# A change to a kernel

A Trainium2 kernel in Tile. Each change is traced through the code before it is run; then its result is given, and at the end why.

## The kernel

This version passes the check below.

~~~python
from contextlib import ExitStack
import concourse.bass as bass
import concourse.tile as tile
from concourse import mybir
from concourse.masks import make_identity
from concourse._compat import with_exitstack
F32 = mybir.dt.float32
F32R = mybir.dt.float32r
AF = mybir.ActivationFunctionType
ALU = mybir.AluOpType
AX = mybir.AxisListType
ET = mybir.EngineType
PSUM = bass.MemoryType.PSUM
DRAM = bass.MemoryType.DRAM
P = 128
LN_EPS = 1e-5
RMS_EPS = 1e-6
LAMBDA_INIT = 0.8
@with_exitstack
def attention_phase(ctx, tc, consts, x, w_qkv, wo, lq1, lq2, lk1, lk2, norm_w, x1_dram, dpool):
    nc = tc.nc
    B, S, E = x.shape
    H, HD = norm_w.shape
    KC = E // P
    NS = S // P
    NHP = H // 2
    HS = S // 2
    SCALE = float(HD) ** -0.5
    ident, neg_half = consts
    wpool = ctx.enter_context(tc.tile_pool(name="a_w", bufs=1))
    wqk = wpool.tile([P, KC, 2 * E], F32, name="wqk")
    wv = wpool.tile([P, KC, E], F32, name="wv")
    wo_sb = wpool.tile([P, KC, E], F32, name="wo_sb")
    nw = wpool.tile([P, NHP, 2, 2, HD], F32, name="nw")
    nlam = wpool.tile([P, 1], F32, name="nlam")
    ones = wpool.tile([P, HD], F32, name="ones")
    nc.gpsimd.memset(ones, 1.0)
    one2 = wpool.tile([P, P], F32R, name="one2")
    nms = [wpool.tile([P, HS], F32R, name=f"nms{i}") for i in range(3)]
    for t in (one2, *nms):
        nc.gpsimd.memset(t.bitcast(F32), 0.0)
    for sm in range(2):
        nc.gpsimd.memset(one2[64 * sm : 64 * sm + 2, :].bitcast(F32), 1.0)
    wsrc = w_qkv.rearrange("(kc p) n -> p kc n", p=P)
    nc.sync.dma_start(wqk, wsrc[:, :, : 2 * E])
    with tc.tile_pool(name="a_stage", bufs=1) as stage:
        lam_in = stage.tile([P, 4, HD], F32, name="lam_in")
        for i, src in enumerate((lq1, lq2, lk1, lk2)):
            nc.sync.dma_start(lam_in[:, i, :], src.partition_broadcast(P))
        lam_pr = stage.tile([P, 2, HD], F32, name="lam_pr")
        nc.vector.tensor_mul(lam_pr, lam_in[:, 0:2, :], lam_in[:, 2:4, :])
        lam_s = stage.tile([P, 2], F32, name="lam_s")
        nc.vector.tensor_reduce(lam_s, lam_pr, AX.X, ALU.add)
        lam_e = stage.tile([P, 2], F32, name="lam_e")
        nc.scalar.activation(lam_e, lam_s, AF.Exp)
        nc.vector.tensor_sub(nlam, lam_e[:, 1:2], lam_e[:, 0:1])
        nc.vector.tensor_scalar_add(nlam, nlam, -LAMBDA_INIT)
        nw_in = stage.tile([P, NHP, 2, HD], F32, name="nw_in")
        nc.sync.dma_start(
            nw_in.rearrange("p a h d -> p (a h d)"),
            norm_w.rearrange("h d -> (h d)").partition_broadcast(P),
        )
        for sh in range(2):
            nc.vector.tensor_scalar_mul(nw[:, :, :, sh, :], nw_in, 1.0 - LAMBDA_INIT)
    nc.sync.dma_start(wv, wsrc[:, :, 2 * E :])
    nc.sync.dma_start(wo_sb, wo.rearrange("(kc p) n -> p kc n", p=P))
    p_x = ctx.enter_context(tc.tile_pool(name="a_x", bufs=2))
    p_hT = ctx.enter_context(tc.tile_pool(name="a_hT", bufs=1))
    p_v = ctx.enter_context(tc.tile_pool(name="a_v", bufs=2))
    p_pc = ctx.enter_context(tc.tile_pool(name="a_pc", bufs=3))
    p_tk = ctx.enter_context(tc.tile_pool(name="a_tk", bufs=4))
    p_tq = ctx.enter_context(tc.tile_pool(name="a_tq", bufs=5))
    p_e = ctx.enter_context(tc.tile_pool(name="a_e", bufs=6))
    p_o = ctx.enter_context(tc.tile_pool(name="a_o", bufs=2))
    p_s = ctx.enter_context(tc.tile_pool(name="a_s", bufs=4))
    p_y = ctx.enter_context(tc.tile_pool(name="a_y", bufs=1))
    ps_mx = ctx.enter_context(tc.tile_pool(name="a_ps_mx", bufs=3, space=PSUM))
    ps_1 = ctx.enter_context(tc.tile_pool(name="a_ps_1", bufs=4, space=PSUM))
    ps_acc = ctx.enter_context(tc.tile_pool(name="a_ps_acc", bufs=1, space=PSUM))
    hT_of, v_of, qk_of, og_of = {}, {}, {}, {}
    def one_bank():
        return ps_1.tile([P, 512], F32, tag="one", name="one")
    def begin_batch(b):
        hT_of[b] = p_hT.tile([P, KC, S], F32, tag="hT", name="hT")
        v_of[b] = p_v.tile([P, NS, E], F32, tag="v", name="v")
        qk_of[b] = dpool.tile([2, E, 4, S], F32, tag="qk", name="qk", bufs=2)
    def norm_tile(b, t):
        xs = p_x.tile([P, E], F32, tag="x", name="xs")
        nc.sync.dma_start(xs, x[b, t * P : (t + 1) * P])
        bs = p_s.tile([P, 6], F32, tag="bs", name="bs")
        mv = p_s.tile([P, 2], F32, tag="mv", name="mv")
        nc.vector.bn_stats(bs, xs)
        nc.vector.bn_aggr(mv, bs)
        rs = p_s.tile([P, 1], F32, tag="rs", name="rs")
        nc.gpsimd.tensor_scalar(rs, mv[:, 1:2], LN_EPS, 1.0, ALU.add, ALU.mult)
        nc.gpsimd.tensor_tensor(rs, rs, neg_half[:, 0:1], ALU.pow)
        nc.vector.tensor_scalar(xs, xs, mv[:, 0:1], rs, ALU.subtract, ALU.mult)
        return xs
    def turn_tile(b, t, xs):
        tr = one_bank()
        for kc in range(KC):
            nc.tensor.transpose(tr[:, kc * P : (kc + 1) * P], xs[:, kc * P : (kc + 1) * P], ident)
        return lambda: nc.scalar.copy(
            hT_of[b][:, :, t * P : (t + 1) * P], tr.rearrange("p (k t) -> p k t", k=KC)
        )
    def value_tile(b, c):
        pv = one_bank()
        for kc in range(KC):
            nc.tensor.matmul(
                pv, hT_of[b][:, kc, c * P : (c + 1) * P], wv[:, kc, :],
                start=(kc == 0), stop=(kc == KC - 1),
            )
        return lambda: nc.scalar.copy(v_of[b][:, c, :], pv)
    def project(b, which, blk, half):
        ps = one_bank()
        c0 = which * E + blk * P
        tok = slice(half * HS, half * HS + HS)
        for kc in range(KC):
            nc.tensor.matmul(
                ps, wqk[:, kc, c0 : c0 + P], hT_of[b][:, kc, tok],
                start=(kc == 0), stop=(kc == KC - 1),
            )
        def post():
            by = SCALE if which == 0 else 1.0
            pc = p_pc.tile([P, 2, HS], F32R, tag="pc", name="pc")
            nc.scalar.activation(pc[:, 0, :], ps, AF.Copy, scale=by)
            nc.vector.scalar_tensor_tensor(
                pc[:, 1, :], ps, by, pc[:, 0, :].bitcast(F32), ALU.mult, ALU.subtract
            )
            dst = qk_of[b][which, blk * P : (blk + 1) * P, :, tok]
            for i in range(2):
                four = dst[:, i::2, :] if which == 0 else dst[:, 2 * i : 2 * i + 2, :]
                nc.sync.dma_start(four, pc.bitcast(F32))
        return post
    tk_of, tq_of = {}, {}
    def stack(b, which, h):
        return qk_of[b][which, h * HD : (h + 1) * HD].rearrange("r i t -> (r i) t")
    def load_keys(g):
        tk_of[g] = p_tk.tile([P, S], F32R, tag="tk", name="tk")
        nc.sync.dma_start(tk_of[g].bitcast(F32), stack(g // H, 1, g % H))
    def load_queries(u):
        b, h = divmod(u // 2, H)
        cols = slice((u % 2) * HS, (u % 2) * HS + HS)
        tq_of[u] = p_tq.tile([P, HS], F32R, tag="tq", name="tq")
        nc.sync.dma_start(tq_of[u].bitcast(F32), stack(b, 0, h)[:, cols])
    nm_of, mt_of = {}, {}
    def max_scores(u, i):
        c, kh = divmod(i, 2)
        if i == 0:
            nm_of[u] = p_s.tile([P, 2, 2, 4], F32, tag="nm", name="nm", bufs=2)
        mx = [ps_mx.tile([P, 512], F32, tag="mx", name="mx") for _ in range(2)]
        for sm in range(2):
            rows = slice(64 * sm, 64 * sm + 64)
            nc.tensor.matmul(
                mx[sm], tq_of[u][rows, c * P : (c + 1) * P],
                tk_of[u // 2][rows, kh * 512 : kh * 512 + 512], start=True, stop=True,
            )
        def post():
            for sm in range(2):
                nc.vector.tensor_reduce(
                    nm_of[u][:, kh, sm, c : c + 1], mx[sm], AX.X, ALU.max, negate=True
                )
            if i == 7:
                nm = nm_of[u]
                nc.vector.tensor_tensor(nm[:, 0], nm[:, 0], nm[:, 1], ALU.min)
        return post
    def max_turn(u):
        nm = nm_of.pop(u)
        tr = one_bank()
        nc.tensor.transpose(tr[0:8, 0:P], nm[:, 0].rearrange("p s c -> p (s c)"), ident)
        def post():
            mt = p_s.tile([8, 2, P], F32R, tag="mt", name="mt", bufs=2)
            nc.vector.tensor_copy(mt[:, 0, :], tr[0:8, 0:P])
            nc.vector.tensor_sub(mt[:, 1, :], tr[0:8, 0:P], mt[:, 0, :].bitcast(F32))
            md = dpool.tile([2, 4, 2, P], F32, tag="md", name="md", bufs=4)
            nc.sync.dma_start(md.rearrange("s c a t -> (s c) a t"), mt.bitcast(F32))
            for sm in range(2):
                nc.sync.dma_start(
                    nms[u % 3][64 * sm : 64 * sm + 2].bitcast(F32)
                    .rearrange("a (c t) -> a c t", c=4),
                    md[sm].rearrange("c a t -> a c t"),
                )
        return post
    e_of, acc_of, avs_of = {}, {}, {}
    def exp_scores(u, kc):
        e = p_e.tile([P, 2, HS], F32, tag="e", name="e")
        st = [one_bank() for _ in range(2)]
        for w, m, cols in (
            (one2, nms[u % 3], slice(0, P)),
            (tk_of[u // 2], tq_of[u], slice(kc * P, (kc + 1) * P)),
        ):
            for sm in range(2):
                rows = slice(64 * sm, 64 * sm + 64)
                nc.tensor.matmul(
                    st[sm], w[rows, cols], m[rows, :], start=(w is one2), stop=(w is not one2)
                )
        for sm in range(2):
            nc.scalar.activation(e[:, sm, :], st[sm], AF.Exp)
        e_of[u, kc] = e
    def values(u, kc):
        b, h = divmod(u // 2, H)
        if kc == 0:
            acc_of[u] = ps_acc.tile([P, HS], F32, tag="acc", name="acc")
        acc, e = acc_of[u], e_of.pop((u, kc))
        v = v_of[b][:, kc, h * HD : (h + 1) * HD]
        for g, (w, sm) in enumerate(((v, 0), (v, 1), (ones, 0), (ones, 1))):
            nc.tensor.matmul(
                acc[32 * g : 32 * g + 32, :], w, e[:, sm, :],
                start=(kc == 0), stop=(kc == NS - 1),
            )
    def evict(u):
        avs = p_s.tile([P, HS], F32, tag="avs", name="avs", bufs=2)
        nc.scalar.copy(avs, acc_of.pop(u))
        avs_of[u] = avs
    def heads_out(u):
        avs = avs_of.pop(u)
        to = one_bank()
        for c in range(4):
            nc.tensor.transpose(to[:, c * P : (c + 1) * P], avs[:, c * P : (c + 1) * P], ident)
        def post():
            parts = to.rearrange("p (c s d) -> p c s d", c=4, s=4)
            rc = p_s.tile([P, 4, 2, 1], F32, tag="rc", name="rc")
            nc.vector.reciprocal(rc, parts[:, :, 2:4, 0:1])
            nc.vector.tensor_scalar_mul(rc[:, :, 1, :], rc[:, :, 1, :], nlam)
            o12 = p_s.tile([P, 4, 2, HD], F32, tag="o12", name="o12", bufs=2)
            nc.vector.tensor_mul(o12, parts[:, :, 0:2, :], rc.to_broadcast([P, 4, 2, HD]))
            n = u // 4
            if u % 8 == 0:
                og_of[n // 2] = p_o.tile([P, 2, 4, P], F32, tag="og", name="og")
            col = (u % 4) * HD
            nc.gpsimd.tensor_add(
                og_of[n // 2][:, n % 2, :, col : col + HD], o12[:, :, 0, :], o12[:, :, 1, :]
            )
        return post
    def rms_norm(m):
        og = og_of[m]
        flat = og.rearrange("p n c r -> p (n c r)")
        sq = p_y.tile([P, 2 * 4 * P], F32, tag="sq", name="sq")
        nc.gpsimd.tensor_mul(sq, flat, flat)
        ss = p_s.tile([P, 32], F32, tag="ss", name="ss")
        nc.vector.tensor_reduce(ss, sq.rearrange("p (g d) -> p g d", d=HD), AX.X, ALU.add)
        nc.gpsimd.tensor_scalar(ss, ss, 1.0 / HD, RMS_EPS, ALU.mult, ALU.add)
        nc.gpsimd.tensor_tensor(ss, ss, neg_half, ALU.pow)
        og_g = flat.rearrange("p (g d) -> p g d", d=HD)
        nc.gpsimd.tensor_mul(
            og_g, og_g, ss.rearrange("p (g o) -> p g o", o=1).to_broadcast([P, 32, HD])
        )
        for i in range(2):
            hp = (2 * m + i) % NHP
            nc.gpsimd.tensor_mul(
                og[:, i], og[:, i],
                nw[:, hp : hp + 1].rearrange("p a h s d -> p a (h s d)").to_broadcast([P, 4, P]),
            )
    def output_rows(n):
        b, hp = divmod(n, NHP)
        xr = p_y.tile([P, E], F32, tag="xr", name="xr")
        rows = x[b].rearrange("(d r) e -> r d e", d=HD)
        for r in range(4):
            nc.sync.dma_start(xr[32 * r : 32 * r + 32, :], rows[4 * hp + r])
        py = one_bank()
        for c in range(KC):
            nc.tensor.matmul(
                py, og_of[n // 2][:, n % 2, c, :], wo_sb[:, c, :],
                start=(c == 0), stop=(c == KC - 1),
            )
        def post():
            y = p_y.tile([P, E], F32, tag="y", name="y")
            nc.vector.tensor_add(y, py, xr)
            nc.sync.dma_start(x1_dram[n], y)
        return post
    def prepare(b):
        tiles = {}
        def norm(t):
            tiles[t] = norm_tile(b, t)
        def turn(t):
            return turn_tile(b, t, tiles.pop(t))
        def turn_and_norm(t):
            post = turn(t)
            if t + 2 < NS:
                norm(t + 2)
            return post
        def start():
            begin_batch(b)
            norm(0)
            norm(1)
        steps = [start]
        steps += [lambda t=t: turn_and_norm(t) for t in range(NS)]
        for blk in range(E // P):
            for which in range(2):
                for half in range(2):
                    steps.append(lambda w=which, k=blk, f=half: project(b, w, k, f))
            steps += [lambda c=c: value_tile(b, c) for c in (2 * blk, 2 * blk + 1)]
        return steps
    AHEAD = 16
    NU = B * H * 2
    def whole(step):
        post = step()
        if post:
            post()
    for step in prepare(0):
        whole(step)
    load_keys(0)
    load_queries(0)
    fill, due = [], []
    done = None
    with tc.manual_schedule(engines={ET.PE, ET.Activation, ET.DVE, ET.Pool}):
        for s in range(-AHEAD, NS * NU + 8, 2):
            u, kc = divmod(s, NS)
            um, im = divmod(s + AHEAD, NS)
            if done is not None:
                evict(done)
                done = None
            if um < NU:
                if im == 0 and um + 1 < NU:
                    if um % 2 == 1:
                        load_keys(um // 2 + 1)
                    load_queries(um + 1)
                max_scores(um, im)()
            if 0 <= u < NU:
                if u % (2 * H) == 0 and kc == 0:
                    fill = prepare(u // (2 * H) + 1) if u + 2 * H < NU else []
                exp_scores(u, kc)
                exp_scores(u, kc + 1)
            reduce = max_scores(um, im + 1) if um < NU else None
            if im == 0 and 0 < um <= NU:
                whole(lambda: max_turn(um - 1))
            if kc == 4 and u >= 1:
                whole(lambda: heads_out(u - 1))
                if u % 8 == 0:
                    m = u // 8 - 1
                    due += [lambda m=m: rms_norm(m), lambda: None]
                    due += [lambda n=2 * m + i: output_rows(n) for i in range(2)]
            if reduce:
                reduce()
            post = None
            if kc == 6 and due:
                post = due.pop(0)()
            elif fill and kc in (2, 6):
                post = fill.pop(0)()
            if 2 <= s < NS * NU + 2:
                uv, kv = divmod(s - 2, NS)
                values(uv, kv)
                values(uv, kv + 1)
                if kv == NS - 2:
                    done = uv
            if post:
                post()
        for step in due:
            whole(step)
@with_exitstack
def ffn_phase(ctx, tc, consts, x1_dram, fast_b, w_fc, w_proj, u, v, gate, out):
    nc = tc.nc
    B, S, E = out.shape
    HID, R = u.shape
    KC = E // P
    NJ = HID // P
    NB = HID // 512
    ident, neg_half = consts
    wpool = ctx.enter_context(tc.tile_pool(name="f_w", bufs=1))
    wfc = wpool.tile([P, KC, HID], F32R, name="wfc")
    wpr = wpool.tile([P, NJ, E], F32R, name="wpr")
    us = wpool.tile([P, HID], F32R, name="us")
    m1h = wpool.tile([P, KC, P], F32R, name="m1h")
    m1l = wpool.tile([P, KC, P], F32R, name="m1l")
    s_fc = wpool.tile([P, NJ], F32, name="s_fc")
    s_pr = wpool.tile([P, E], F32, name="s_pr")
    ts = [wpool.tile([P, 512], F32R, name=f"ts{i}") for i in range(2)]
    for t in (*ts, m1h, m1l):
        nc.gpsimd.memset(t.bitcast(F32), 0.0)
    ps_y = ctx.enter_context(tc.tile_pool(name="f_ps_y", bufs=4, space=PSUM))
    ps_f = ctx.enter_context(tc.tile_pool(name="f_ps_f", bufs=2, space=PSUM))
    ps_t = ctx.enter_context(tc.tile_pool(name="f_ps_t", bufs=2, space=PSUM))
    p_x = ctx.enter_context(tc.tile_pool(name="f_x", bufs=2))
    p_h = ctx.enter_context(tc.tile_pool(name="f_h", bufs=2))
    p_hT = ctx.enter_context(tc.tile_pool(name="f_hT", bufs=2))
    p_r = ctx.enter_context(tc.tile_pool(name="f_r", bufs=3))
    p_s = ctx.enter_context(tc.tile_pool(name="f_s", bufs=2))
    p_o = ctx.enter_context(tc.tile_pool(name="f_o", bufs=3))
    def split(hi, lo, src):
        nc.scalar.copy(hi, src)
        nc.vector.tensor_sub(lo, src, hi.bitcast(F32))
    def ternary(pool, w, width, scale):
        sc = pool.tile([P, 2], F32, tag="sc", name="sc")
        nc.vector.tensor_reduce(scale, w, AX.X, ALU.add, apply_absolute_value=True)
        nc.vector.tensor_scalar(scale, scale, 1.0 / width, 1e-5, ALU.mult, ALU.max)
        nc.vector.tensor_scalar_mul(sc[:, 0:1], scale, 0.5)
        nc.vector.tensor_scalar_mul(sc[:, 1:2], scale, -0.5)
        t = pool.tile([P, width], F32, tag="t", name="t")
        nc.vector.tensor_scalar(t, w, sc[:, 1:2], None, ALU.is_lt)
        nc.vector.scalar_tensor_tensor(t, w, sc[:, 0:1], t, ALU.is_gt, ALU.subtract)
        return t
    with (
        tc.tile_pool(name="f_const", bufs=1) as const,
        tc.tile_pool(name="f_stage", bufs=2) as stage,
    ):
        fb_sb = const.tile([R, R], F32, name="fb_sb")
        nc.sync.dma_start(fb_sb, fast_b)
        v_sb = const.tile([R, E], F32, name="v_sb")
        nc.sync.dma_start(v_sb, v)
        g_sb = const.tile([P, 1], F32, name="g_sb")
        nc.sync.dma_start(g_sb, gate.partition_broadcast(P))
        u_sb = const.tile([P, NJ, R], F32, name="u_sb")
        nc.sync.dma_start(u_sb, u.rearrange("(j p) r -> p j r", p=P))
        for j in range(NJ):
            w = stage.tile([P, E], F32, tag="wf", name="wf")
            nc.sync.dma_start(w, w_fc[j * P : (j + 1) * P, :])
            t = ternary(stage, w, E, s_fc[:, j : j + 1])
            tr = ps_t.tile([P, KC, P], F32, tag="tr", name="tr")
            for kc in range(KC):
                nc.tensor.transpose(tr[:, kc, :], t[:, kc * P : (kc + 1) * P], ident)
            nc.scalar.copy(wfc[:, :, j * P : (j + 1) * P], tr)
        rs_fc = const.tile([P, NJ], F32, name="rs_fc")
        nc.vector.reciprocal(rs_fc, s_fc)
        nc.vector.tensor_scalar_mul(rs_fc, rs_fc, g_sb)
        nc.vector.tensor_mul(
            u_sb, u_sb, rs_fc.rearrange("p (j o) -> p j o", o=1).to_broadcast([P, NJ, R])
        )
        uh = const.tile([P, NJ, R], F32R, name="uh")
        nc.vector.tensor_copy(uh, u_sb)
        ur = const.tile([P, NJ, P], F32, name="ur")
        nc.gpsimd.memset(ur, 0.0)
        for i in range(2):
            nc.vector.tensor_copy(ur[:, :, 32 * i : 32 * i + R], uh.bitcast(F32))
            nc.vector.tensor_sub(ur[:, :, 32 * i + R : 32 * i + 2 * R], u_sb, uh.bitcast(F32))
        for jj in range(NJ // 4):
            tr = ps_t.tile([P, 4, P], F32, tag="tr", name="tr")
            for a in range(4):
                nc.tensor.transpose(tr[:, a, :], ur[:, 4 * jj + a, :], ident)
            nc.scalar.copy(us[:, jj * 512 : (jj + 1) * 512], tr.rearrange("p a h -> p (a h)"))
        fbT = const.tile([R, R], F32, name="fbT")
        pf = ps_t.tile([P, 512], F32, tag="tr", name="pf")
        nc.tensor.matmul(pf[0:R, 0:R], fb_sb, ident[0:R, 0:R], start=True, stop=True)
        nc.vector.tensor_copy(fbT, pf[0:R, 0:R])
        pm = ps_t.tile([P, KC, R], F32, tag="tr", name="pm")
        for kc in range(KC):
            nc.tensor.matmul(
                pm[:, kc, :], v_sb[:, kc * P : (kc + 1) * P], fbT, start=True, stop=True
            )
        m1 = const.tile([P, KC, 4, R], F32, name="m1")
        for i in range(4):
            nc.vector.tensor_copy(m1[:, :, i, :], pm)
        m1f = m1.rearrange("p k a r -> p k (a r)")
        nc.vector.tensor_copy(m1h[:, :, 0 : 4 * R], m1f)
        nc.vector.tensor_sub(m1l[:, :, 0 : 4 * R], m1f, m1h[:, :, 0 : 4 * R].bitcast(F32))
    with tc.tile_pool(name="f_stage2", bufs=2) as stage:
        sc4 = stage.tile([P, KC], F32, name="sc4")
        for i in range(KC):
            w = stage.tile([P, HID], F32, tag="wp", name="wp")
            nc.sync.dma_start(w, w_proj[i * P : (i + 1) * P, :])
            t = ternary(stage, w, HID, sc4[:, i : i + 1])
            for jj in range(NJ // 4):
                tr = ps_t.tile([P, 4, P], F32, tag="tr", name="tr")
                for a in range(4):
                    j = 4 * jj + a
                    nc.tensor.transpose(tr[:, a, :], t[:, j * P : (j + 1) * P], ident)
                nc.scalar.copy(wpr[:, 4 * jj : 4 * jj + 4, i * P : (i + 1) * P], tr)
            scb = stage.tile([P, P], F32, tag="scb", name="scb")
            nc.vector.tensor_copy(scb, sc4[:, i : i + 1].to_broadcast([P, P]))
            pb = ps_t.tile([P, 512], F32, tag="tr", name="pb")
            nc.tensor.matmul(pb[:, 0:P], scb, ident, start=True, stop=True)
            nc.scalar.copy(s_pr[:, i * P : (i + 1) * P], pb[:, 0:P])
    NG = B * S // 512
    x_of, hT_of, ts_of = {}, {}, {}
    def norm(g):
        xs = p_x.tile([P, 4, E], F32, tag="x", name="xs")
        nc.sync.dma_start(xs, x1_dram[4 * g : 4 * g + 4].rearrange("n p e -> p n e"))
        hTh = p_hT.tile([P, KC, 512], F32R, tag="hTh", name="hTh")
        hTl = p_hT.tile([P, KC, 512], F32R, tag="hTl", name="hTl")
        mv = p_s.tile([P, 4, 2], F32, tag="mv", name="mv")
        for i in range(4):
            bs = p_s.tile([P, 6], F32, tag="bs", name="bs")
            nc.vector.bn_stats(bs, xs[:, i, :])
            nc.vector.bn_aggr(mv[:, i, :], bs)
        rs = p_s.tile([P, 4], F32, tag="rs", name="rs")
        nc.gpsimd.tensor_scalar(rs, mv[:, :, 1], LN_EPS, 1.0, ALU.add, ALU.mult)
        nc.gpsimd.tensor_tensor(rs, rs, neg_half[:, 0:4], ALU.pow)
        for i in range(4):
            h = p_h.tile([P, E], F32, tag="h", name="h")
            nc.vector.tensor_scalar(
                h, xs[:, i, :], mv[:, i, 0:1], rs[:, i : i + 1], ALU.subtract, ALU.mult
            )
            tr = ps_t.tile([P, KC, P], F32, tag="tr", name="tr")
            for kc in range(KC):
                nc.tensor.transpose(tr[:, kc, :], h[:, kc * P : (kc + 1) * P], ident)
            cols = slice(i * P, (i + 1) * P)
            split(hTh[:, :, cols], hTl[:, :, cols], tr)
        x_of[g], hT_of[g] = xs, (hTh, hTl)
    def low_rank(g):
        pt = ps_t.tile([P, 512], F32, tag="tr", name="pt")
        n = 0
        for kc in range(KC):
            for m in (m1h, m1l):
                for hT in hT_of[g]:
                    nc.tensor.matmul(
                        pt, m[:, kc, :], hT[:, kc, :], start=(n == 0), stop=(n == 4 * KC - 1)
                    )
                    n += 1
        t = ts[g % 2]
        nc.scalar.copy(t[0:32, :], pt[0:32, :])
        th = p_r.tile([64, 512], F32R, tag="th", name="th")
        nc.scalar.copy(th[32:64, :], pt[32:64, :])
        nc.vector.tensor_sub(t[32:64, :], pt[32:64, :], th[32:64, :].bitcast(F32))
        ts_of[g] = t
    def hidden(g, j):
        pf = ps_f.tile([P, 512], F32, tag="f", name="pf")
        cols = slice(j * P, (j + 1) * P)
        for kc in range(KC):
            for i, hT in enumerate(hT_of[g]):
                nc.tensor.matmul(
                    pf, wfc[:, kc, cols], hT[:, kc, :], start=(kc == 0 and i == 0), stop=False
                )
        nc.tensor.matmul(pf, us[:, cols], ts_of[g], start=False, stop=True)
        r = p_r.tile([P, 512], F32, tag="r", name="r")
        nc.scalar.activation(r, pf, AF.Relu, scale=s_fc[:, j : j + 1])
        r2 = p_r.tile([P, 512], F32, tag="r2", name="r2")
        nc.gpsimd.tensor_mul(r2, r, r)
        r2h = p_r.tile([P, 512], F32R, tag="r2h", name="r2h")
        r2l = p_r.tile([P, 512], F32R, tag="r2l", name="r2l")
        nc.vector.tensor_copy(r2h, r2)
        nc.vector.tensor_sub(r2l, r2, r2h.bitcast(F32))
        return r2h, r2l
    def contract(ys, j, r2s):
        for i in range(4):
            for k, r2 in enumerate(r2s):
                nc.tensor.matmul(
                    ys[i], r2[:, i * P : (i + 1) * P], wpr[:, j, :],
                    start=(j == 0 and k == 0), stop=(j == NJ - 1 and k == 1),
                )
    norm(0)
    low_rank(0)
    for g in range(NG):
        ys = [ps_y.tile([P, E], F32, tag="y", name="y") for _ in range(4)]
        pending = []
        for j in range(NJ):
            pending.append((j, hidden(g, j)))
            if len(pending) > 2:
                contract(ys, *pending.pop(0))
            if j == NJ // 2 and g + 1 < NG:
                norm(g + 1)
        if g + 1 < NG:
            low_rank(g + 1)
        for p in pending:
            contract(ys, *p)
        xs = x_of.pop(g)
        for i in range(4):
            b, hp = divmod(4 * g + i, 8)
            o = p_o.tile([P, E], F32, tag="o", name="o")
            nc.vector.tensor_mul(o, ys[i], s_pr)
            nc.gpsimd.tensor_add(o, o, xs[:, i, :])
            rows = out[b].rearrange("(d r) e -> r d e", d=32)
            for r in range(4):
                nc.gpsimd.dma_start(rows[4 * hp + r], o[32 * r : 32 * r + 32, :])
@with_exitstack
def block_kernel(
    ctx: ExitStack, tc: tile.TileContext, x, w_qkv, wo, lq1, lq2, lk1, lk2, norm_w,
    fast_b, w_fc, w_proj, u, v, gate, out,
):
    nc = tc.nc
    B, S, E = x.shape
    cpool = ctx.enter_context(tc.tile_pool(name="consts", bufs=1))
    dpool = ctx.enter_context(tc.tile_pool(name="scratch", bufs=1, space=DRAM))
    ident = cpool.tile([P, P], F32, name="ident")
    make_identity(nc, ident)
    neg_half = cpool.tile([P, 32], F32, name="neg_half")
    nc.gpsimd.memset(neg_half, -0.5)
    consts = (ident, neg_half)
    x1_dram = dpool.tile([B * S // P, P, E], F32, name="x1_dram")
    attention_phase(tc, consts, x, w_qkv, wo, lq1, lq2, lk1, lk2, norm_w, x1_dram, dpool)
    ffn_phase(tc, consts, x1_dram, fast_b, w_fc, w_proj, u, v, gate, out)
_INS = [
    "L0_attn_x", "L0_attn_w_qkv", "L0_attn_wo", "L0_attn_lambda_q1", "L0_attn_lambda_q2",
    "L0_attn_lambda_k1", "L0_attn_lambda_k2", "L0_attn_norm_w", "L0_ffn_fast_b",
    "L0_ffn_w_fc", "L0_ffn_w_proj", "L0_ffn_u", "L0_ffn_v", "L0_ffn_gate",
]
def kernel(**inputs):
    import numpy as np
    import concourse.bacc as bacc
    from concourse.bass_utils import run_bass_kernel_spmd
    nc = bacc.Bacc("TRN2", target_bir_lowering=False, num_devices=1)
    arrays, args = {}, []
    for name in _INS:
        a = np.ascontiguousarray(inputs[name])
        arrays[f"in_{name}"] = a
        args.append(
            nc.dram_tensor(f"in_{name}", a.shape, mybir.dt.from_np(a.dtype), kind="ExternalInput").ap()
        )
    out = nc.dram_tensor("out_0", arrays["in_L0_attn_x"].shape, F32, kind="ExternalOutput").ap()
    with tile.TileContext(nc) as tc:
        block_kernel(tc, *args, out)
    r = run_bass_kernel_spmd(nc, [arrays], core_ids=[0])
    return r.results[0]["out_0"]
~~~

## The check

Each version is built for the chip and then run in the instruction-level simulator with its race detector on. The run must end, and the outputs must be finite and agree with the reference within bounds. A version can fail by a data race, a semaphore race, a deadlock, NaN or inf, wrong values, a read of memory that it has not written, or a refusal by the build. The simulator fills memory that was never written with NaN and refuses most reads of bytes that still belong to an earlier tile. Tile gives a tile its slot at its first write; tiles of one tag take their slots in the order in which the code first writes them, while other ready work may be reordered; a deadlock over slots is found when the kernel is built. The race detector takes semaphore waits and drains, with what follows from them, as order. Queue order serves between TensorE's matmuls and transposes, except in the row-tile case below; on another engine it does not order a compute instruction's write after an earlier compute instruction's read, whatever the distance. It also counts as data races, when nothing orders them, two engines on one PSUM bank and 32-partition quadrant, reads included; two matmuls from different row tiles of one tiling mode into one bank and quadrant; and two Pool instructions in which different Q7 cores both read or both write the same 16 partitions, the cores being counted from each operand's start partition. A wait on an engine's compute instruction covers its earlier compute instructions. Most reads of SBUF or PSUM bytes last written under another tensor's name are refused, padding included.

## Change 1, to the kernel above

~~~diff
--- before.py
+++ after.py
@@ -64,14 +64,15 @@
             nc.vector.tensor_scalar_mul(nw[:, :, :, sh, :], nw_in, 1.0 - LAMBDA_INIT)
     nc.sync.dma_start(wv, wsrc[:, :, 2 * E :])
     nc.sync.dma_start(wo_sb, wo.rearrange("(kc p) n -> p kc n", p=P))
-    p_x = ctx.enter_context(tc.tile_pool(name="a_x", bufs=2))
+    p_x = ctx.enter_context(tc.tile_pool(name="a_x", bufs=3))
     p_hT = ctx.enter_context(tc.tile_pool(name="a_hT", bufs=1))
     p_v = ctx.enter_context(tc.tile_pool(name="a_v", bufs=2))
-    p_pc = ctx.enter_context(tc.tile_pool(name="a_pc", bufs=3))
-    p_tk = ctx.enter_context(tc.tile_pool(name="a_tk", bufs=4))
+    p_pc = ctx.enter_context(tc.tile_pool(name="a_pc", bufs=2))
+    p_tk = ctx.enter_context(tc.tile_pool(name="a_tk", bufs=3))
     p_tq = ctx.enter_context(tc.tile_pool(name="a_tq", bufs=5))
-    p_e = ctx.enter_context(tc.tile_pool(name="a_e", bufs=6))
-    p_o = ctx.enter_context(tc.tile_pool(name="a_o", bufs=2))
+    p_e = ctx.enter_context(tc.tile_pool(name="a_e", bufs=5))
+    p_es = ctx.enter_context(tc.tile_pool(name="a_es", bufs=2))
+    p_o = ctx.enter_context(tc.tile_pool(name="a_o", bufs=3))
     p_s = ctx.enter_context(tc.tile_pool(name="a_s", bufs=4))
     p_y = ctx.enter_context(tc.tile_pool(name="a_y", bufs=1))
     ps_mx = ctx.enter_context(tc.tile_pool(name="a_ps_mx", bufs=3, space=PSUM))
@@ -84,7 +85,7 @@
         hT_of[b] = p_hT.tile([P, KC, S], F32, tag="hT", name="hT")
         v_of[b] = p_v.tile([P, NS, E], F32, tag="v", name="v")
         qk_of[b] = dpool.tile([2, E, 4, S], F32, tag="qk", name="qk", bufs=2)
-    def norm_tile(b, t):
+    def norm_stats(b, t):
         xs = p_x.tile([P, E], F32, tag="x", name="xs")
         nc.sync.dma_start(xs, x[b, t * P : (t + 1) * P])
         bs = p_s.tile([P, 6], F32, tag="bs", name="bs")
@@ -94,6 +95,8 @@
         rs = p_s.tile([P, 1], F32, tag="rs", name="rs")
         nc.gpsimd.tensor_scalar(rs, mv[:, 1:2], LN_EPS, 1.0, ALU.add, ALU.mult)
         nc.gpsimd.tensor_tensor(rs, rs, neg_half[:, 0:1], ALU.pow)
+        return xs, mv, rs
+    def norm_apply(xs, mv, rs):
         nc.vector.tensor_scalar(xs, xs, mv[:, 0:1], rs, ALU.subtract, ALU.mult)
         return xs
     def turn_tile(b, t, xs):
@@ -181,9 +184,11 @@
                     md[sm].rearrange("c a t -> a c t"),
                 )
         return post
-    e_of, acc_of, avs_of = {}, {}, {}
+    e_of, es_of, acc_of, avs_of = {}, {}, {}, {}
     def exp_scores(u, kc):
-        e = p_e.tile([P, 2, HS], F32, tag="e", name="e")
+        if kc % 2 == 0:
+            e_of[u, kc // 2] = p_e.tile([P, 2, 2, HS], F32, tag="e", name="e")
+        e = e_of[u, kc // 2]
         st = [one_bank() for _ in range(2)]
         for w, m, cols in (
             (one2, nms[u % 3], slice(0, P)),
@@ -195,62 +200,92 @@
                     st[sm], w[rows, cols], m[rows, :], start=(w is one2), stop=(w is not one2)
                 )
         for sm in range(2):
-            nc.scalar.activation(e[:, sm, :], st[sm], AF.Exp)
-        e_of[u, kc] = e
+            nc.scalar.activation(e[:, kc % 2, sm, :], st[sm], AF.Exp)
+    def add_up(u, kc):
+        e = e_of[u, kc // 2]
+        if kc == 2:
+            es_of[u] = p_es.tile([P, 2, 2, HS], F32, tag="es", name="es")
+            nc.gpsimd.tensor_add(es_of[u], e_of[u, 0], e)
+        elif kc > 2:
+            nc.gpsimd.tensor_add(es_of[u], es_of[u], e)
+    def quarters(out, w, e, start, stop):
+        for g in range(4):
+            nc.tensor.matmul(
+                out[32 * g : 32 * g + 32, :], w,
+                e[:, g // 2, (g % 2) * (HS // 2) : (g % 2 + 1) * (HS // 2)],
+                start=start, stop=stop,
+            )
     def values(u, kc):
         b, h = divmod(u // 2, H)
         if kc == 0:
-            acc_of[u] = ps_acc.tile([P, HS], F32, tag="acc", name="acc")
-        acc, e = acc_of[u], e_of.pop((u, kc))
-        v = v_of[b][:, kc, h * HD : (h + 1) * HD]
-        for g, (w, sm) in enumerate(((v, 0), (v, 1), (ones, 0), (ones, 1))):
-            nc.tensor.matmul(
-                acc[32 * g : 32 * g + 32, :], w, e[:, sm, :],
-                start=(kc == 0), stop=(kc == NS - 1),
-            )
+            acc_of[u] = ps_acc.tile([P, HS // 2], F32, tag="acc", name="acc")
+        quarters(
+            acc_of[u], v_of[b][:, kc, h * HD : (h + 1) * HD], e_of[u, kc // 2][:, kc % 2],
+            kc == 0, kc == NS - 1,
+        )
     def evict(u):
-        avs = p_s.tile([P, HS], F32, tag="avs", name="avs", bufs=2)
-        nc.scalar.copy(avs, acc_of.pop(u))
-        avs_of[u] = avs
+        avs_of[u] = p_s.tile([P, 2, HS // 2], F32, tag="avs", name="avs", bufs=3)
+        nc.scalar.copy(avs_of[u][:, 0, :], acc_of.pop(u))
+    def fold(u):
+        es = es_of[u]
+        nc.vector.tensor_add(es[:, 0], es[:, 0], es[:, 1])
+    def sums(u):
+        ps = one_bank()
+        quarters(ps[:, 0 : HS // 2], ones, es_of.pop(u)[:, 0], True, True)
+        return lambda: nc.scalar.copy(avs_of[u][:, 1, :], ps[:, 0 : HS // 2])
     def heads_out(u):
         avs = avs_of.pop(u)
         to = one_bank()
-        for c in range(4):
-            nc.tensor.transpose(to[:, c * P : (c + 1) * P], avs[:, c * P : (c + 1) * P], ident)
+        for i in range(2):
+            for c in range(2):
+                nc.tensor.transpose(
+                    to[:, (2 * i + c) * P : (2 * i + c + 1) * P],
+                    avs[:, i, c * P : (c + 1) * P], ident,
+                )
         def post():
-            parts = to.rearrange("p (c s d) -> p c s d", c=4, s=4)
-            rc = p_s.tile([P, 4, 2, 1], F32, tag="rc", name="rc")
-            nc.vector.reciprocal(rc, parts[:, :, 2:4, 0:1])
-            nc.vector.tensor_scalar_mul(rc[:, :, 1, :], rc[:, :, 1, :], nlam)
-            o12 = p_s.tile([P, 4, 2, HD], F32, tag="o12", name="o12", bufs=2)
-            nc.vector.tensor_mul(o12, parts[:, :, 0:2, :], rc.to_broadcast([P, 4, 2, HD]))
+            parts = to.rearrange("p (i c s a d) -> p i s c a d", i=2, c=2, s=2, a=2)
+            rc = p_s.tile([P, 2, 2, 2], F32, tag="rc", name="rc")
+            for sm in range(2):
+                nc.vector.reciprocal(rc[:, sm], parts[:, 1, sm, :, :, 0])
+            nc.vector.tensor_scalar_mul(rc[:, 1], rc[:, 1], nlam)
+            o12 = p_s.tile([P, 2, 2, 2, HD], F32, tag="o12", name="o12", bufs=2)
+            for sm in range(2):
+                nc.vector.tensor_mul(
+                    o12[:, sm], parts[:, 0, sm],
+                    rc[:, sm].rearrange("p c (a o) -> p c a o", o=1)
+                    .to_broadcast([P, 2, 2, HD]),
+                )
             n = u // 4
-            if u % 8 == 0:
-                og_of[n // 2] = p_o.tile([P, 2, 4, P], F32, tag="og", name="og")
+            if u % 4 == 0:
+                og_of[n] = p_o.tile([P, 4, P], F32, tag="og", name="og")
             col = (u % 4) * HD
+            og = og_of[n][:, :, col : col + HD]
             nc.gpsimd.tensor_add(
-                og_of[n // 2][:, n % 2, :, col : col + HD], o12[:, :, 0, :], o12[:, :, 1, :]
+                og.rearrange("p (a c) d -> p c a d", a=2), o12[:, 0], o12[:, 1]
             )
         return post
-    def rms_norm(m):
-        og = og_of[m]
-        flat = og.rearrange("p n c r -> p (n c r)")
-        sq = p_y.tile([P, 2 * 4 * P], F32, tag="sq", name="sq")
-        nc.gpsimd.tensor_mul(sq, flat, flat)
-        ss = p_s.tile([P, 32], F32, tag="ss", name="ss")
-        nc.vector.tensor_reduce(ss, sq.rearrange("p (g d) -> p g d", d=HD), AX.X, ALU.add)
+    sq_of, ss_of = {}, {}
+    def rms_squares(n):
+        sq_of[n] = p_y.tile([P, 4, P], F32, tag="sq", name="sq")
+        nc.gpsimd.tensor_mul(sq_of[n], og_of[n], og_of[n])
+    def rms_sums(n):
+        ss_of[n] = p_s.tile([P, 16], F32, tag="ss", name="ss")
+        nc.vector.tensor_reduce(
+            ss_of[n], sq_of.pop(n).rearrange("p c (g d) -> p (c g) d", d=HD), AX.X, ALU.add
+        )
+    def rms_apply(n):
+        og, ss = og_of[n], ss_of.pop(n)
         nc.gpsimd.tensor_scalar(ss, ss, 1.0 / HD, RMS_EPS, ALU.mult, ALU.add)
-        nc.gpsimd.tensor_tensor(ss, ss, neg_half, ALU.pow)
-        og_g = flat.rearrange("p (g d) -> p g d", d=HD)
+        nc.gpsimd.tensor_tensor(ss, ss, neg_half[:, 0:16], ALU.pow)
+        og_g = og.rearrange("p c (g d) -> p (c g) d", d=HD)
         nc.gpsimd.tensor_mul(
-            og_g, og_g, ss.rearrange("p (g o) -> p g o", o=1).to_broadcast([P, 32, HD])
-        )
-        for i in range(2):
-            hp = (2 * m + i) % NHP
-            nc.gpsimd.tensor_mul(
-                og[:, i], og[:, i],
-                nw[:, hp : hp + 1].rearrange("p a h s d -> p a (h s d)").to_broadcast([P, 4, P]),
-            )
+            og_g, og_g, ss.rearrange("p (g o) -> p g o", o=1).to_broadcast([P, 16, HD])
+        )
+        hp = n % NHP
+        nc.gpsimd.tensor_mul(
+            og, og,
+            nw[:, hp : hp + 1].rearrange("p a h s d -> p a (h s d)").to_broadcast([P, 4, P]),
+        )
     def output_rows(n):
         b, hp = divmod(n, NHP)
         xr = p_y.tile([P, E], F32, tag="xr", name="xr")
@@ -260,7 +295,7 @@
         py = one_bank()
         for c in range(KC):
             nc.tensor.matmul(
-                py, og_of[n // 2][:, n % 2, c, :], wo_sb[:, c, :],
+                py, og_of[n][:, c, :], wo_sb[:, c, :],
                 start=(c == 0), stop=(c == KC - 1),
             )
         def post():
@@ -269,22 +304,18 @@
             nc.sync.dma_start(x1_dram[n], y)
         return post
     def prepare(b):
-        tiles = {}
-        def norm(t):
-            tiles[t] = norm_tile(b, t)
-        def turn(t):
-            return turn_tile(b, t, tiles.pop(t))
-        def turn_and_norm(t):
-            post = turn(t)
-            if t + 2 < NS:
-                norm(t + 2)
-            return post
+        stats, tiles = {}, {}
         def start():
             begin_batch(b)
-            norm(0)
-            norm(1)
-        steps = [start]
-        steps += [lambda t=t: turn_and_norm(t) for t in range(NS)]
+            stats[0] = norm_stats(b, 0)
+        def advance(t):
+            post = turn_tile(b, t, tiles.pop(t)) if t >= 0 else None
+            if t + 1 < NS:
+                tiles[t + 1] = norm_apply(*stats.pop(t + 1))
+            if t + 2 < NS:
+                stats[t + 2] = norm_stats(b, t + 2)
+            return post
+        steps = [start] + [lambda t=t: advance(t) for t in range(-1, NS)]
         for blk in range(E // P):
             for which in range(2):
                 for half in range(2):
@@ -304,7 +335,7 @@
     fill, due = [], []
     done = None
     with tc.manual_schedule(engines={ET.PE, ET.Activation, ET.DVE, ET.Pool}):
-        for s in range(-AHEAD, NS * NU + 8, 2):
+        for s in range(-AHEAD, NS * (NU + 2) + 2, 2):
             u, kc = divmod(s, NS)
             um, im = divmod(s + AHEAD, NS)
             if done is not None:
@@ -316,35 +347,44 @@
                         load_keys(um // 2 + 1)
                     load_queries(um + 1)
                 max_scores(um, im)()
+            if kc == 2 and 1 <= u <= NU:
+                fold(u - 1)
             if 0 <= u < NU:
                 if u % (2 * H) == 0 and kc == 0:
                     fill = prepare(u // (2 * H) + 1) if u + 2 * H < NU else []
                 exp_scores(u, kc)
                 exp_scores(u, kc + 1)
+                add_up(u, kc)
             reduce = max_scores(um, im + 1) if um < NU else None
-            if im == 0 and 0 < um <= NU:
-                whole(lambda: max_turn(um - 1))
-            if kc == 4 and u >= 1:
-                whole(lambda: heads_out(u - 1))
-                if u % 8 == 0:
-                    m = u // 8 - 1
-                    due += [lambda m=m: rms_norm(m), lambda: None]
-                    due += [lambda n=2 * m + i: output_rows(n) for i in range(2)]
+            post = None
+            if kc == 0:
+                if 0 < um <= NU:
+                    whole(lambda: max_turn(um - 1))
+                if 2 <= u <= NU + 1:
+                    whole(lambda: heads_out(u - 2))
+                    if u % 4 == 1:
+                        n = u // 4 - 1
+                        due += [lambda n=n: rms_squares(n), lambda n=n: rms_sums(n)]
+                        due += [lambda n=n: rms_apply(n), lambda: None]
+                        due += [lambda n=n: output_rows(n)]
+            if kc == 4 and 1 <= u <= NU:
+                post = sums(u - 1)
             if reduce:
                 reduce()
-            post = None
-            if kc == 6 and due:
-                post = due.pop(0)()
-            elif fill and kc in (2, 6):
-                post = fill.pop(0)()
+            after = None
+            if kc in (2, 4) and due:
+                after = due.pop(0)()
+            elif fill and (kc == 6 or kc == 2 and len(fill) % 4 == 0):
+                after = fill.pop(0)()
             if 2 <= s < NS * NU + 2:
                 uv, kv = divmod(s - 2, NS)
                 values(uv, kv)
                 values(uv, kv + 1)
                 if kv == NS - 2:
                     done = uv
-            if post:
-                post()
+            for step in (post, after):
+                if step:
+                    step()
         for step in due:
             whole(step)
 @with_exitstack
~~~

### Trace

1. Diff hunks in order.
   - Pools: `a_x` 2→3, `a_pc` 3→2, `a_tk` 4→3, `a_e` 6→5 with tiles twice as large, new `a_es` with 2, `a_o` 2→3 with tiles half as large.
   - `norm_tile` becomes `norm_stats` and `norm_apply`.
   - `exp_scores` writes pair tiles `[P, 2, 2, HS]`. `add_up` sums them on Pool into `es`.
   - `quarters`/`values`: `acc` becomes `[P, HS // 2]` and holds only the value products. `evict`, `fold` and `sums` fill `avs` `[P, 2, HS // 2]`.
   - `heads_out` uses a new index order, with one `og` per `n`.
   - `rms_norm` is split into three steps. `output_rows` indexes `og_of[n]`.
   - `prepare` uses `advance(t)` for t from -1. The main loop has a new end, a new `due` cadence and a new `fill` condition.

2. Sizes. `turn_tile` puts KC blocks of 128 in a 512-column bank and `y` adds `py` to `xr` of width E, so E=512 and KC=4. `max_scores` covers two `kh` halves of 512, so S=1024, HS=512 and NS=8. Accumulator groups of 32 rows give HD=32, so H=16, NHP=8 and NU=32·B. B is not printed.

3. Space, in bytes per partition, with small tiles padded to 32.
   - Weights and constants: 16384+8192+8192+4096+32+128+512+6144+640 = 44320.
   - x 6144, hT 16384, v 32768, pc 8192, tk 12288, tq 10240, e 40960, es 16384, og 6144, `a_y` 6144.
   - `a_s`: bs, mv, rs, nm and rc 128 each, ss 256, mt 2048, avs 6144, o12 2048, in all 11136.
   - The total is 211104. The Trainium skill's SBUF page gives 224 KiB less 16 KiB of scratch, about 208 KiB, so about 1,700 remain. Coarser padding would come near the limit; the printed lines do not show more.

4. Index order. `quarters` writes `out[32 * g ...]` from `e[:, g // 2, (g % 2) * 256 ...]`, so g = 2·sm + a and column j is token 256a + j. After the transposes, `"p (i c s a d) -> p i s c a d"` is 2·2·2·2·32 = 512 elements, and token = 256a + 128c + p. The output view `"p (a c) d -> p c a d"` puts that in block 2a + c, the old block. `rc[:, sm]` and `parts[:, 1, sm, :, :, 0]` are both [P, 2, 2]. Values are in place.

5. Denominators. At kc=2, `es` = pair 0 + pair 1; kc=4 and kc=6 add pairs 2 and 3. `fold(u - 1)` at kc=2 adds the two parities, and `sums` at kc=4 multiplies by `ones`. All eight key chunks enter once. Pool reads only SBUF, and every operand starts at partition 0.

6. Slots.
   - `e` pair 0 is last read at kc=2, and other pairs in the following iteration by `values`; five slots suffice.
   - `es(u)` ends at kc=4 of u+1 and `es(u+2)` starts at kc=2 of u+2; two suffice.
   - `tk`: at um=2k+1, tiles k-1, k and k+1 are live. `tk(k-2)` was last read at u=2k-3, while the load comes at u=2k-1; three suffice.
   - `acc` with one slot: `evict(done)` comes at kc=2 before `values(u, 0)` of the same iteration.
   - `avs` half 0 is written at kc=2 and half 1 at kc=4, before `heads_out` at kc=0 of u+2.
   - `og(n)` lives from u=4n+2 to 4n+7; at most two are live.

7. PSUM "one" banks. At kc=4 four `st` tiles come first, then `ps`, then perhaps `py`. The exps that release `st` precede them on ACT, and the deferred copies sit before the next iteration's exps. No cycle forms.

8. End of loop. The last s is 8(NU+2). `fold(NU-1)` and `sums(NU-1)` run at u=NU, and `heads_out(NU-1)` at u=NU+1. The remaining `due` steps run in `for step in due`. Each group has five steps and there are eight places per four units, so none is stranded.

9. Does `fill` finish in its window? `prepare` now returns 1 + 9 + 4·6 = 34 steps: `[start]`, `range(-1, NS)`, and per `blk` four projections and two `value_tile`. At the next `u % (2 * H) == 0`, `fill = prepare(...) if ... else []` replaces whatever is left. So 34 pops are needed in 32 units.

10. Pops are at kc=6, one per u with no contest, 32 in all. The extra ones need `kc == 2 and len(fill) % 4 == 0` with `due` empty, since `if kc in (2, 4) and due:` comes first. `due` gets five entries at u≡1 (mod 4), u≥5, and takes kc=2 at u≡1, 2 and 3.

11. First window, lengths at kc=2: u=0: 34, no. u=1: 33, no. u=2: 32 with `due` empty, so one extra pop; after kc=6, 30. u=3: 30, no. u=4: 29, no; after kc=6, 28. u=5: 28 is a multiple of four, but `due` was filled at kc=0 of this same u and takes the place; after kc=6, 27. From then on the length at kc=2 is 33-u. At u=8 it is 25, at u=16 it is 17, at u=28 it is 5: always 1 mod 4 where `due` is empty, and a multiple of four exactly at u≡1, where `due` blocks. After u=31, 33 steps have been popped and one remains.

12. The one left is the last appended, `value_tile(1, 7)`, for blk=3. At u=32, kc=0 the assignment discards it. `begin_batch(1)` allocated `v_of[1]`, and chunks 0 to 6 are written; nothing else writes `v_of[1][:, 7, :]`. `values(32, 7)` then reads `v_of[b][:, kc, ...]` with kc=7, so for B≥2 it reads unwritten bytes.

13. Could these bytes be old data? `v` has two slots; batch 0 uses one and batch 1 the other, unused before. A later window would lose two steps: no `due`-free kc=2 there meets a multiple of four, because the length at u≡0 is 2 mod 4. The old loop had 33 steps and up to two places per unit, which explains why it did not lose any.

14. B=1 would need no `fill` and escape. The two-slot `v` and `qk` and the code preparing the next batch point to B of at least 2. Races and deadlock found no support above; space is the lesser risk. Forecast: a read of the never-written eighth value chunk of batch 1, which would carry NaN onward if it were let through.

Verdict before the run: it reads memory that it has not written, or goes out of bounds (chance of passing: 9 in 100).

### Result

The version read memory that it had not written, or went out of bounds.

~~~text
RuntimeError: Attempt to read data for sbuf tensor v_765 (id: 90) accessed memory that's uninitialized
~~~

## Trying a fix

Steps 9 to 12 found it: `v_765` (id 90) is likely batch 1's `v` tile, unwritten where `value_tile(1, 7)` was discarded. The repair must supply 34 pops in 32 units; the extra-pop condition must avoid units where `due` holds kc=2. The same line serves later windows.

~~~diff
--- before.py
+++ after.py
@@ -375,5 +375,5 @@
             if kc in (2, 4) and due:
                 after = due.pop(0)()
-            elif fill and (kc == 6 or kc == 2 and len(fill) % 4 == 0):
+            elif fill and (kc == 6 or kc == 2 and u % 4 == 0):
                 after = fill.pop(0)()
             if 2 <= s < NS * NU + 2:
~~~

`due` is filled at u≡1 (mod 4) and is empty again after kc=2 of u≡3, so kc=2 at u≡0 is always free. That offers 8 extra places, 40 for 34 steps, in every window. The steps keep their order, no tile grows, and at kc=2 only four `st` banks compete with the step's one. A race or wrong value that the early stop hid remains possible, but none shows in the code. Chance of passing: 88 in 100.

The patched version passed the check.

The run confirms that the missing step was the fault: the same check passes once every step fits in its window; the patched version was not run on a chip. It cures the fault and gives up nothing of the change. The try's "must avoid units where `due` holds kc=2" is too strong: by the count a plain `kc == 2` would do, as the `due` branch comes first; it was not run. Another place to mend is the reassignment, which could run the leftover steps first; that was not run either.

## Why change 1 failed

The rule that decides is in the code: `fill = prepare(...) if ... else []` overwrites whatever is left, so every window needs at least as many reachable pops as steps. The old loop had 33 steps and tried `fill` at both kc=2 and kc=6, with `due` taking only kc=6. On a chip the matmul would use stale bytes: harm, by the code, not run.

The trace in hindsight. The forecast was right, and for the right cause. Steps 9 to 12 decided it, and their counts hold. Step 7's "then perhaps `py`" at kc=4 is false: `due` gets its five steps at kc=0 of u≡1 and is popped at kc=2 and kc=4, so inside the loop the fifth, `output_rows`, always falls at kc=2 of u≡3, where no `ps` is taken. Its finding that no cycle forms stands.

Step 13's two lost steps in a later window also recount: the length at u≡0 is 2 mod 4, so only the 32 places at kc=6 remain. The patched version has 40 places and pops the 34th step at offset 26 of the window.

Step 14 inferred B of at least 2 from the pools. The message bears it out, since for B=1 every value chunk is written before the loop. Step 3's 211104 bytes re-add, and the run shows that the build accepted the space; that sum assumed 32-byte padding per partition.

To carry over. When a list of deferred steps is lengthened, or its pop condition or the places another queue takes are changed, count the steps against the pops reachable in one window, leaving out the places another queue takes first, before the list is reassigned.
